# A change to a kernel

A Trainium2 kernel in raw Bass. Each change is traced through the code before it is run; then its result is given, and at the end why.

## The kernel

This version passes the check below. Parts that the changes do not touch are left out, as marked.

~~~python
from contextlib import ExitStack
import concourse.bass as bass
from concourse import mybir
ALU = mybir.AluOpType
ACT = mybir.ActivationFunctionType
AX = mybir.AxisListType
F32 = mybir.dt.float32
BF16 = mybir.dt.bfloat16
F32R = mybir.dt.float32r
U32 = mybir.dt.uint32
I32 = mybir.dt.int32
P = 128
HEADS = 16
SUB = 2 * HEADS
PARTS = 3
ROWS = 48
KROWS = ROWS + 2
CHUNK = 4
NCH = 2 * SUB // CHUNK
SLOT = 32
LAMBDA_INIT = 0.8
EPS = 1e-5
ROUTE_SCALE = 2.5
TOPK = 2
COMBINE_AT = (8, 13)
TURN_AT = (7, 12, 15)
class Step:
    def __init__(self, k, off, unroll=2):
        self.k, self.off, self.unroll = k, off, unroll
    def plus(self, n):
        return Step(self.k, self.off + n, self.unroll)
    def idx(self):
        return self.off if self.k is None else self.k * self.unroll + self.off
    def par(self):
        return self.off % 2
    def pair(self):
        return Step(self.k, self.off // 2, self.unroll // 2)
    def is_in(self, lo, hi):
        return self.k is not None or lo <= self.off < hi
def program(nc, x, ctxT, lq1, lk1, lq2, lk2, wqT, wkT, wvT, gate_wT, w_gu, w_dn, ws_gu, ws_dn, out):
    NB, _, D = x.shape
    NS = NB // 2
    T = NB * P
    E = gate_wT.shape[-1]
    NT = T // P + E
    E2 = TOPK * E
    REG = T + 2 * P
    N_FIRST = E // 2 * REG
    DK = D // P
    SHH = SUB // 2
    DH = D // HEADS
    HALF = DH // 2
    SW = 2 * P
    HID = w_dn.shape[0]
    VW = 2 * HEADS * SLOT
    RW = D + 4
    C_W, C_TOK = D, D + 2
    RING = 16
    assert NS % 2 == 0 and NB >= 28 and E == 16 and NT % 16 == 0 and E // 2 * REG < 1 << 24 and DK == 2
    assert HALF * SHH == P and HID == P and 2 * NT <= 512 and 4 * E <= 64
    x_g = x.rearrange("(g u) p d -> g p u d", u=2)
    stack_dram = nc.dram_tensor("stack_dram", (2, 2, 2 * PARTS, 2, 2, HALF, SHH, P), BF16, kind="Internal").ap()
    rows_dram = [nc.dram_tensor(f"rows_dram{k}", (N_FIRST, RW), F32, kind="Internal").ap() for k in range(TOPK)]
    out_g = out.rearrange("(g u) p d -> g p u d", u=2)
    out_rows = out.rearrange("b p d -> (b p) d")
    with ExitStack() as st:
        def sb(name, shape, dt=F32):
            return st.enter_context(nc.sbuf_tensor(name, shape, dt))
        def ps(name):
            return st.enter_context(nc.psum_tensor(name, [P, 512], F32))
        def sem(name):
            return st.enter_context(nc.semaphore(name))
# ... lines 73 to 76 left out
        tp_ps, gu_ps, hp_ps, eo_ps = st_ps, mx_ps, o_ps, ms_ps
        w_gu_sb = sb("w_gu_sb", [P, E, DK, 2 * HID])
        w_dn_sb = sb("w_dn_sb", [P, E, D])
        ws_gu_sb = sb("ws_gu_sb", [P, DK, 2 * HID])
        ws_dn_sb = sb("ws_dn_sb", [P, D])
        w_in = sb("w_in", [P, 3, DK, D])
        gw_sb = sb("gw_sb", [P, DK, E])
        stacks = sb("stacks", [P, max(4 * SHH * SW // 2, RING * RW)])
        tok = [stacks[:, i * RW:(i + 1) * RW] for i in range(RING)]
        def stack(n):
            return stacks.bitcast(BF16)[:, n * SHH * SW:(n + 1) * SHH * SW].rearrange("p (u j t) -> p u j t", u=2, j=SHH)
        q_st, k_st = [stack(0), stack(1)], [stack(2), stack(3)]
        prob = [sb(f"prob{i}", [P, 512]) for i in range(4)]
        qp = sb("qp", [P, PARTS, 512], BF16)
        kp = sb("kp", [P, PARTS, 512], BF16)
# ... lines 92 to 116 left out
        rowt = [sb(f"rowt{i}", [P, 2, RW]) for i in range(2)]
# ... lines 118 to 138 left out
        ez = sb("ez", [P, 2 * E, 2])
# ... lines 140 to 144 left out
        no_row = sb("no_row", [P, RW])
        base = sb("base", [P, 2, E2])
        pb = sb("pb", [P, 2, E2])
        hotp = sb("hotp", [P, 2, TOPK, E])
# ... lines 149 to 174 left out
        row_tab = sb("row_tab", [1, TOPK * NT], I32)
# ... lines 176 to 186 left out
        d_stk = [[sem(f"d_stk{u}{h}") for h in range(2)] for u in range(2)]
        d_m = [sem(f"d_m{i}") for i in range(2)]
        d_scat = [sem(f"d_scat{i}") for i in range(2)]
        d_pad = [sem(f"d_pad{k}") for k in range(TOPK)]
        d_out = [sem(f"d_out{i}") for i in range(2)]
        d_row = [sem(f"d_row{i}") for i in range(RING)]
        d_eo = [sem(f"d_eo{i}") for i in range(RING)]
        v_tab, p_tab, v_row, v_pad = sem("v_tab"), sem("p_tab"), sem("v_row"), sem("v_pad")
        p_tp, a_tp, p_gu, a_gate, v_hid = sem("p_tp"), sem("a_tp"), sem("p_gu"), sem("a_gate"), sem("v_hid")
        p_hp, a_hT, p_eo, v_res = sem("p_hp"), sem("a_hT"), sem("p_eo"), sem("v_res")
        g_ones, g_tok = sem("g_ones"), sem("g_tok")
        p_xT, p_v, p_q, p_k = sem("p_xT"), sem("p_v"), sem("p_q"), sem("p_k")
        p_hT, p_lg, p_pf, p_mT = sem("p_hT"), sem("p_lg"), sem("p_pf"), sem("p_mT")
        p_st, p_pv, p_mx, p_o, a_o = sem("p_st"), sem("p_pv"), sem("p_mx"), sem("p_o"), sem("a_o")
        p_su, p_sd = sem("p_su"), sem("p_sd")
        a_x, a_v, a_q, a_sh, a_dn = sem("a_x"), sem("a_v"), sem("a_q"), sem("a_sh"), sem("a_dn")
        a_k, a_n1, a_n2 = sem("a_k"), sem("a_n1"), sem("a_n2")
        a_h, a_e, a_mT, a_exp, a_lam = sem("a_h"), sem("a_e"), sem("a_mT"), sem("a_exp"), sem("a_lam")
        v_q, v_red, v_mx, v_s1, v_s2 = sem("v_q"), sem("v_red"), sem("v_mx"), sem("v_s1"), sem("v_s2")
        v_mxa, v_ps, v_zero, v_sg, v_sh = sem("v_mxa"), sem("v_ps"), sem("v_zero"), sem("v_sg"), sem("v_sh")
        v_bs, v_rl, v_cb, v_b1, v_b2, v_lam = sem("v_bs"), sem("v_rl"), sem("v_cb"), sem("v_b1"), sem("v_b2"), sem("v_lam")
        v_rt, v_hot, v_pf, v_pos = sem("v_rt"), sem("v_hot"), sem("v_pf"), sem("v_pos")
        g_set, a_qb, g_qs, g_kr, a_kb, g_ks = (sem("g_set"), sem("a_qb"), sem("g_qs"), sem("g_kr"), sem("a_kb"),
                                               sem("g_ks"))
        g_mxa, g_mx = sem("g_mxa"), sem("g_mx")
        g_att, g_x2, g_r1, g_r2, g_nb1, g_nb2 = (sem("g_att"), sem("g_x2"), sem("g_r1"), sem("g_r2"), sem("g_nb1"),
                                                 sem("g_nb2"))
        g_base, g_ve1, g_ve2 = sem("g_base"), sem("g_ve1"), sem("g_ve2")
        passed = sem("passed")
        SETUP = 30
        N_W = 10
        N_SPLIT = 3
        Q_RUNS, K_RUNS = ((0, 0, 3), (3, 0, 2), (5, 0, 1)), ((0, 0, 2), (2, 0, 2), (4, 0, 1), (5, 2, 1))
        PW_Q, PW_K = len(Q_RUNS) * 16, len(K_RUNS) * 16
        STK = 2 * 16
        MR = 2 * 16
        SCAT = 4 * 16
        TAB_COUNT, TAB_TILES, TAB_PAST = 3, 7, 15
        RT = 10
        first, lo, hi, end = -4, 4, NS - 6, NS + 2
        def wait(eng, sem, inc, s, j=0, last=None, plain=False):
            if s.k is None:
                v = inc * s.off + j
                if last is not None:
                    v = min(v, inc * last)
                if v > 0:
                    eng.wait_ge(sem, v)
            else:
                eng.wait_ge(sem, s.k * (s.unroll * inc) + (inc * s.off + j))
                if plain or eng.engine in (mybir.EngineType.SP, mybir.EngineType.Pool):
                    eng.sem_inc(passed, 1)
        def wait_par(eng, sems, inc, s, before=0):
            ring = len(sems)
            v = inc * (s.off // ring + 1) + before
            if s.k is None:
                if v > 0:
                    eng.wait_ge(sems[s.off % ring], v)
            else:
                eng.wait_ge(sems[s.off % ring], s.k * (inc * s.unroll // ring) + v)
                if eng.engine in (mybir.EngineType.SP, mybir.EngineType.Pool):
                    eng.sem_inc(passed, 1)
        def pipeline(eng, body, first, lo, hi, end, unroll):
            for it in range(first, lo):
                body(Step(None, it))
            with eng.Fori(0, (hi - lo) // unroll) as k:
                for off in range(unroll):
                    body(Step(k, lo + off, unroll))
            for it in range(hi, end):
                body(Step(None, it))
        def steps(eng, body):
            pipeline(eng, body, first, lo, hi, end, 2)
        N_ALL = TOPK * NT
        MID = NT - 16, NT + 16
        LAST = MID[1] + (N_ALL - 8 - MID[1]) // 16 * 16
        def tiles(eng, body):
            for j in range(-8, 16):
                body(Step(None, j))
            with eng.Fori(0, (MID[0] - 16) // 16) as k:
                for off in range(16):
                    body(Step(k, 16 + off, 16))
            for j in range(*MID):
                body(Step(None, j))
            with eng.Fori(0, (LAST - MID[1]) // 16) as k:
                for off in range(16):
                    body(Step(k, MID[1] + off, 16))
            for j in range(LAST, N_ALL + 2):
                body(Step(None, j))
        def load(eng, entry, most):
            return nc.values_load(entry, engines=(eng.engine,), min_val=0, max_val=most,
                                  skip_runtime_bounds_check_because="VectorE clamps the tables' entries")
        def pad_rows(eng, k, lo, hi):
            for e in range(k * E + lo, k * E + hi):
                r = load(eng, pad_tab[0:1, e:e + 1], N_FIRST - P)
                eng.dma_start(rows_dram[k][bass.ds(r, P), :], no_row[:, :]).then_inc(d_pad[k], 16)
        def rnd(ap):
            return ap.bitcast(F32R)
        split_w = [(w_in[:, n, :, :], w_hi[:, n, :, :], w_lo[:, n, :, :]) for n in range(3)]
        block = st.enter_context(nc.Block())
        @block.sync
        def _(sp):
# ... lines 287 to 293 left out
            for n, src in enumerate((lq1, lq2, lk1, lk2)):
                sp.dma_start(lam_in[:, n, :], src.partition_broadcast(P)).then_inc(d_w, 16)
            def put_parts(s, n, part, landed):
                for u in range(2):
                    for h in range(2):
                        wait(sp, d_stk[u][h], STK, s, -STK)
                for r, first, m in (Q_RUNS, K_RUNS)[n]:
                    sp.dma_start(stack_dram[s.par(), n, r:r + m].rearrange("r h u d j t -> (d j) (r h u) t"),
                                 part[:, first:first + m, :].rearrange("p r (v t) -> p (r v) t", t=P)).then_inc(landed, 16)
            def load_stacks(s, u, h):
                p = s.par()
                for n, buf in ((0, q_st[p]), (1, k_st[p])):
                    sp.dma_start(buf[64 * h:64 * h + ROWS, u, :, :].rearrange("p j t -> p (j t)"),
                                 stack_dram[p, n, :, h, u].rearrange("r d j t -> r d (j t)")).then_inc(d_stk[u][h], 16)
            def put_max(s, u):
                wait(sp, a_mT, 2, s, u + 1)
                for h in range(2):
                    row = 64 * h + ROWS
                    sp.dma_start(q_st[s.par()][row:row + 2, u, :, :],
                                 mxT[u][2 * SHH * h:2 * SHH * (h + 1), :]).then_inc(d_m[u], 16)
            def step(it):
                b, n2, xs, r = it.plus(1), it.plus(2), it.plus(4), it.plus(-2)
                p = it.par()
                if b.is_in(0, NS):
                    wait(sp, p_st, NCH, it)
                    wait(sp, p_mx, NCH, b)
                    load_stacks(b, 1, 1)
                    load_stacks(b, 1, 0)
                if n2.is_in(0, NS):
                    wait(sp, g_qs, 1, n2, 1)
                    put_parts(n2, 0, qp, d_qw)
                if it.is_in(0, NS):
                    put_max(it, 1)
                if n2.is_in(0, NS):
                    wait(sp, g_ks, 1, n2, 1)
                    put_parts(n2, 1, kp, d_kw)
                if xs.is_in(1, NS):
                    wait(sp, g_cl, 1, xs)
                    sp.dma_start(c_in[:, :, :],
                                 ctxT[bass.ds(xs.idx(), 1)].rearrange("g p k t -> (g p) k t")).then_inc(d_c, 16)
                if n2.is_in(0, NS):
                    wait(sp, p_st, NCH, it, NCH // 2)
                    wait(sp, p_mx, NCH, b, NCH // 2)
                    wait(sp, d_qw, PW_Q, n2, PW_Q)
                    wait(sp, d_kw, PW_K, n2, PW_K)
                    if n2.k is None and n2.off < 2:
                        sp.wait_ge(g_ones, n2.off + 1)
                    load_stacks(n2, 0, 1)
                    load_stacks(n2, 0, 0)
                if b.is_in(0, NS):
                    put_max(b, 0)
                if b.is_in(0, NS):
                    wait(sp, g_x2, 4, it, 0)
                    sp.dma_start(x_res[1 - p][:, :, :],
                                 x_g[bass.ds(b.idx(), 1)].rearrange("g p u d -> (g p) u d")).then_inc(d_res[1 - p], 16)
                if r.is_in(0, NS):
                    wait(sp, g_base, 1, r, 1)
                    sp.dma_start(out_g[bass.ds(r.idx(), 1)].rearrange("g p u d -> (g p) u d"),
                                 base_t[p][:, :, :]).then_inc(d_out[p], 16)
                if xs.plus(1).is_in(1, NS):
                    wait(sp, a_n1, 2, xs, 2)
                    sp.dma_start(x_in[:, :, :],
                                 x_g[bass.ds(xs.plus(1).idx(), 1)].rearrange("g p u d -> (g p) u d")).then_inc(d_x, 16)
                if it.k is None and 0 <= it.off < lo:
                    e = slice(it.off * E // lo, (it.off + 1) * E // lo)
                    sp.dma_start(w_gu_sb[:, e], w_gu[:, e]).then_inc(d_we, 16)
                    sp.dma_start(w_dn_sb[:, e, :], w_dn[:, e]).then_inc(d_we, 16)
            steps(sp, step)
            sp.wait_ge(v_pad, 1)
            pad_rows(sp, 0, 0, E // 2)
            sp.wait_ge(d_pad[0], 16 * E)
            for i in range(2):
                sp.wait_ge(d_scat[i], SCAT * (NS // 2))
            sp.wait_ge(v_row, 2)
            sp.wait_ge(p_st, NCH * NS)
            sp.wait_ge(p_mx, NCH * NS)
            def tile(j):
                t = j.plus(8)
                if t.is_in(0, N_ALL):
                    if t.k is None and t.off == RING:
                        pad_rows(sp, 1, 0, E)
                    if t.k is None and t.off == NT:
                        sp.wait_ge(d_pad[1], 16 * E)
                    wait_par(sp, d_eo, 16, t.plus(-RING))
                    r = load(sp, row_tab[0:1, bass.ds(t.idx(), 1)], N_FIRST - P)
                    sp.dma_start(tok[t.off % RING][:, :],
                                 rows_dram[t.off // NT][bass.ds(r, P), :]).then_inc(d_row[t.off % RING], 16)
            tiles(sp, tile)
            for i in range(RING):
                sp.wait_ge(d_eo[i], 16 * (N_ALL // RING))
        @block.tensor
        def _(pe):
            pe.wait_ge(d_w, 16 * N_W)
            pe.wait_ge(g_set, SETUP)
            pe.wait_ge(v_wl, N_SPLIT)
            M0, M1 = ms_ps
            OT, TO = o_ps
            def scores(s, k, i):
                u, c = divmod(k, NCH // 2)
                h, p, j = c // 4, s.par(), CHUNK * (c % 4) + i
                return pe.matmul(st_ps[k % 2][:, i * P:(i + 1) * P], k_st[p][64 * h:64 * h + KROWS, u, j, :],
                                 q_st[p][64 * h:64 * h + KROWS, u, j, :], start=True, stop=True)
            def maxima(s, k, i):
                u, c = divmod(k ^ 4, NCH // 2)
                h, p, j = c // 4, s.par(), CHUNK * (c % 4) + i
                return pe.matmul(mx_ps[k % 2][:, i * P:(i + 1) * P], q_st[p][64 * h:64 * h + ROWS, u, j, :],
                                 k_st[p][64 * h:64 * h + ROWS, u, j, :], start=True, stop=True)
# ... lines 401 to 438 left out
            def turn_max(s, u):
                wait(pe, (g_mx, v_mx)[u], 1, s, 1, plain=True)
                pe.transpose(TO.bitcast(BF16)[0:2 * SUB, 0:P], mxp[:, u, :, :, :].rearrange("p h r j -> p (h r j)"), identb[:, :]).then_inc(p_mT, 1)
            def turn(src, bank, done):
                for u in range(2):
                    for h in range(DK):
                        mm = pe.transpose(bank[:, h * SW + u * P:h * SW + (u + 1) * P], src[:, u, h * P:(h + 1) * P],
                                          ident[:, :])
                mm.then_inc(done, 1)
            def product(out_ps, still, moving, start, stop):
                pe.matmul(out_ps, rnd(still[0]), rnd(moving[0]), start=start, stop=False)
                pe.matmul(out_ps, rnd(still[0]), rnd(moving[1]), start=False, stop=False)
                return pe.matmul(out_ps, rnd(still[1]), rnd(moving[0]), start=False, stop=stop)
            def project(n, src, bank, m):
                for h in range(DK):
                    mm = product(bank[:, m * SW:(m + 1) * SW], [w[:, n, h, m * P:(m + 1) * P] for w in (w_hi, w_lo)],
                                 [c[:, h, :] for c in src], h == 0, h == DK - 1)
                return mm
            def value(s, u):
                for h in range(DK):
                    mm = product(M0[:, u * SW:(u + 1) * SW], [c[s.par()][:, h, u * P:(u + 1) * P] for c in (c_hi, c_lo)],
                                 [w[:, 2, h, :] for w in (w_hi, w_lo)], h == 0, h == DK - 1)
                return mm
            def gate_up(k):
                for h in range(DK):
                    mm = pe.matmul(M1[:, k * SW:(k + 1) * SW], ws_gu_sb[:, h, k * HID:(k + 1) * HID], h2T[:, h, :],
                                   start=(h == 0), stop=(h == DK - 1))
                return mm
            def logits():
                for u in range(2):
                    for h in range(DK):
                        mm = pe.matmul(M0[:, u * E:(u + 1) * E], h2T[:, h, u * P:(u + 1) * P], gw_sb[:, h, :],
                                       start=(h == 0), stop=(h == DK - 1))
                return mm
# ... lines 473 to 555 left out
            def step(it):
                b, d = it.plus(1), it.plus(-1)
                for k in range(NCH):
                    cur, prev = it.is_in(0, NS), k < 2 and d.is_in(0, NS)
                    if cur or prev or k >= 2:
                        if it.is_in(0, NS + (1 if k < 2 else 0)):
                            wait(pe, a_exp, NCH, it, k - 1)
                    both(it, b, k, cur, b.is_in(0, NS))
                    if k == 1 and prev:
                        attend(d, NCH - 2)
                    elif k % 2 and k > 1 and cur:
                        attend(it, k - 3)
                    side(it, k)
# ... lines 569 to 596 left out
            def expert_of(t):
                if (t.k is None, t.off) not in held:
                    held[t.k is None, t.off] = load(pe, expert_tab[0:1, bass.ds(t.idx(), 1)], E - 1)
                return held[t.k is None, t.off]
            def tile(j):
                t = j.plus(2)
                up = expert_of(t) if t.is_in(0, N_ALL) else None
                t = j.plus(-2)
                down = expert_of(t) if t.is_in(0, N_ALL) else None
                t = j.plus(4)
                if t.is_in(0, N_ALL):
                    wait_par(pe, d_row, 16, t)
                    wait(pe, a_tp, 1, t, -1)
                    for h in range(DK):
                        mm = pe.transpose(tp_ps[t.off % 2][:, h * P:(h + 1) * P], tok[t.off % RING][:, h * P:(h + 1) * P],
                                          ident[:, :])
                    mm.then_inc(p_tp, 1)
                t = j.plus(2)
                if t.is_in(0, N_ALL):
                    wait(pe, a_tp, 1, t, 1)
                    wait(pe, v_hid, 1, t, -1)
                    for h in range(DK):
                        mm = pe.matmul(gu_ps[t.off % 2][:, 0:2 * HID], rows_T[t.off % 4][:, h * P:(h + 1) * P],
                                       w_gu_sb[:, bass.ds(up, 1), h, :].rearrange("p e n -> p (e n)"), start=(h == 0),
                                       stop=(h == DK - 1))
                    mm.then_inc(p_gu, 1)
                t = j
                if t.is_in(0, N_ALL):
                    wait(pe, v_hid, 1, t, 1)
                    wait(pe, a_hT, 1, t, -1)
                    pe.transpose(hp_ps[t.off % 2][:, 0:P], hid[t.off % 4][:, :], ident[:, :]).then_inc(p_hp, 1)
                t = j.plus(-2)
                if t.is_in(0, N_ALL):
                    wait(pe, a_hT, 1, t, 1)
                    wait(pe, v_res, 1, t, -1)
                    pe.matmul(eo_ps[t.off % 2][:, 0:D], hid_T[t.off % 4][:, :],
                              w_dn_sb[:, bass.ds(down, 1), :].rearrange("p e n -> p (e n)"), start=True,
                              stop=True).then_inc(p_eo, 1)
            tiles(pe, tile)
        @block.scalar
        def _(act):
            M0, M1 = ms_ps
            TO = o_ps[1]
# ... lines 640 to 645 left out
            def copy_max(s, u):
                wait(act, p_mT, 2, s, u + 1)
                wait(act, d_m[u], MR, s)
                nc.scalar.activation(mxT[u][:, :], TO.bitcast(BF16)[0:2 * SUB, 0:P], ACT.Copy).then_inc(a_mT, 1)
            def norm(s, src, mv, nb, dst, g_nb, a_done):
                wait(act, g_nb, 2, s, 2)
                for u in range(2):
                    nc.scalar.activation(dst[:, u, :], src[:, u, :], ACT.Identity, bias=nb[:, u:u + 1],
                                         scale=mv[:, u, 1:2]).then_inc(a_done, 1)
# ... lines 655 to 661 left out
            def step(it):
                a, b, k2, d, xs, r = it.plus(3), it.plus(1), it.plus(2), it.plus(-1), it.plus(4), it.plus(-2)
                do_a, do_b, do_k, do_c, do_d, do_xs, do_r = (s.is_in(0, NS) for s in (a, b, k2, it, d, xs, r))
                for k in range(NCH):
# ... lines 666 to 718 left out
                    if k == 12 and do_d:
                        wait(act, p_hT, 1, d)
                        wait_par(act, d_scat, SCAT, d.plus(-2))
                        norm(d, x2[d.par()], mv2, nb2, rowt[d.par()][:, :, 0:D], g_nb2, a_n2)
                    if k == 13 and do_a:
# ... lines 724 to 732 left out
                        wait(act, d_kw, PW_K, a)
                        wait(act, g_kr, 1, a)
                        nc.scalar.activation(kp[:, 0, :], M0[:, :], ACT.Copy).then_inc(a_k, 1)
                        nc.scalar.activation(k_all[:, :], M0[:, :], ACT.Copy).then_inc(a_k, 1)
            steps(act, step)
            act.wait_ge(v_pad, 1)
            pad_rows(act, 0, E // 2, E)
            def tile(j):
                t = j.plus(4)
                if t.is_in(0, N_ALL):
                    wait(act, p_tp, 1, t, 1)
                    wait(act, p_gu, 1, t, -3)
                    nc.scalar.activation(rows_T[t.off % 4][:, :], tp_ps[t.off % 2][:, 0:D], ACT.Copy).then_inc(a_tp, 1)
                t = j.plus(2)
                if t.is_in(0, N_ALL):
                    wait(act, p_gu, 1, t, 1)
                    wait(act, v_hid, 1, t, -3)
                    nc.scalar.activation(gate[t.off % 4][:, :], gu_ps[t.off % 2][:, 0:HID], ACT.Silu).then_inc(a_gate, 1)
                t = j
                if t.is_in(0, N_ALL):
                    wait(act, p_hp, 1, t, 1)
                    wait(act, p_eo, 1, t, -3)
                    nc.scalar.activation(hid_T[t.off % 4][:, :], hp_ps[t.off % 2][:, 0:P], ACT.Copy).then_inc(a_hT, 1)
            tiles(act, tile)
        @block.vector
        def _(dve):
            v = nc.vector
            M0, M1 = ms_ps
            TO = o_ps[1]
# ... lines 762 to 784 left out
            def low(s, bank, a_done, high, out, v_done):
                wait(dve, a_done, 1, s, 1)
                v.tensor_tensor(rnd(out[:, :, :]), bank[:, :], high[:, :, :], ALU.subtract).then_inc(v_done, 1)
            def rest(s, bank, a_done, part, tmp, g_done, v_done):
                wait(dve, a_done, 1, s, 1)
                wait(dve, g_done, 1, s)
                v.tensor_tensor(tmp[:, :], bank[:, :], part[:, 0, :], ALU.subtract).then_inc(v_done, 1)
# ... lines 792 to 823 left out
            def shared_hidden(s):
                wait(dve, a_sh, 1, s, 1)
                v.scalar_tensor_tensor(sh_g[:, :], sh_t[:, :], 1.0, M1[:, 0:SW], ALU.add, ALU.mult).then_inc(v_sg, 1)
                wait(dve, v_sg, 1, s, 1)
                wait(dve, p_sd, 1, s)
                v.scalar_tensor_tensor(sh_h[:, :], sh_g[:, :], 0.5, M1[:, SW:2 * SW], ALU.mult, ALU.mult).then_inc(v_sh, 1)
# ... lines 830 to 847 left out
            def places(s):
# ... lines 849 to 852 left out
                wait(dve, p_pf, 1, s, 1)
                v.tensor_reduce(both, top[:, :, 0:TOPK], AX.X, ALU.add).then_inc(v_rt, 1)
                v.tensor_tensor(base[:, 1, :], base[:, 0, :], tot[:, 0, :], ALU.add).then_inc(v_ps, 1)
                wait(dve, v_rt, RT, s, 8)
                v.tensor_scalar(safe, both, 1e-20, None, ALU.add).then_inc(v_rt, 1)
                wait(dve, v_ps, 3, s, 1)
                v.tensor_tensor(place.rearrange("p (u e) -> p u e", u=2), place.rearrange("p (u e) -> p u e", u=2),
                                base[:, :, :], ALU.add).then_inc(v_ps, 1)
                wait(dve, v_rt, RT, s, 9)
                v.reciprocal(part, safe).then_inc(v_rt, 1)
                wait(dve, v_ps, 3, s, 2)
                v.tensor_tensor(base[:, 0, :], base[:, 1, :], tot[:, 1, :], ALU.add).then_inc(v_bs, 1)
                v.tensor_tensor(hotp[:, :, :, :].rearrange("p u k e -> p (u k e)"),
                                hot[:, :, :, :].rearrange("p u k e -> p (u k e)"), place, ALU.mult).then_inc(v_ps, 1)
                wait(dve, v_rt, RT, s, 10)
                v.scalar_tensor_tensor(row[:, :, C_W:C_W + TOPK], top[:, :, 0:TOPK], ROUTE_SCALE,
                                       part.unsqueeze(2).to_broadcast([P, 2, TOPK]), ALU.mult,
                                       ALU.mult).then_inc(v_pf, 1)
            def positions(s):
                wait(dve, v_ps, 3, s, 3)
                wait_par(dve, d_scat, SCAT, s.plus(-2))
                with nc.allow_low_precision(reason="one place among zeros, a whole number below 2**24"):
                    v.tensor_reduce(posi[s.par()][:, :, :], hotp[:, :, :, :], AX.X, ALU.add,
                                    apply_absolute_value=True).then_inc(v_pos, 1)
            def step(it):
                a, b, d, xs, r = it.plus(3), it.plus(1), it.plus(-1), it.plus(4), it.plus(-2)
                do_a, do_b, do_c, do_d, do_xs, do_r = (s.is_in(0, NS) for s in (a, b, it, d, xs, r))
                for k in range(NCH):
                    if do_b:
                        reduce_max(b, k)
                    if k == 0 and do_d:
                        combine(d, 2)
                    if k == 0 and do_a:
                        low(a, M1, a_x, x_hi, x_lo, v_x)
                    if k == 2 and do_xs:
                        wait(dve, d_x, 16, xs, 16)
                        stats(xs, x_in, bs1, mv1, v_b1, v_s1, a_n1)
                    if k == 5 and do_d:
                        combine(d, 3)
                    if k == 6 and do_r:
                        shared_hidden(r)
                    if k == 7 and do_r:
                        best_two(r)
                    if k in COMBINE_AT and do_c:
                        combine(it, COMBINE_AT.index(k))
                    if k == 8 and do_r:
                        choice(r)
                    if k == 9 and do_d:
                        wait(dve, g_x2, 4, d, 4)
                        stats(d, x2[d.par()], bs2, mv2, v_b2, v_s2, a_n2)
                    if k == 12 and do_r:
                        places(r)
                    if k == 12 and do_a:
                        rest(a, M1, a_q, qp, q_rest, g_qs, v_q)
                    if k == 13 and do_r:
                        positions(r)
            steps(dve, step)
            n_tab = [0]
            def tab(ins):
                ins.then_inc(v_tab, 1)
                n_tab[0] += 1
                dve.wait_ge(v_tab, n_tab[0])
# ... lines 915 to 940 left out
            dve.wait_ge(p_tab, 3)
            v.tensor_scalar(expert_tab[:, :], M0[0:1, 0:TOPK * NT], float(E - 1), None, ALU.min).then_inc(v_row, 1)
            tab(v.tensor_scalar(over[:, :], M0[0:1, 0:TOPK * NT], float(E), None, ALU.is_ge))
            tab(v.scalar_tensor_tensor(row_g[:, :].rearrange("p (k t) -> p k t", k=TOPK),
# ... lines 945 to 947 left out
            for k in range(TOPK):
                half = slice(k * NT, (k + 1) * NT)
                tab(v.scalar_tensor_tensor(row_d[:, half], row_f[:, half], pad_f[:, k * E:k * E + 1], over[:, half],
                                           ALU.subtract, ALU.mult))
            v.tensor_tensor(row_tab[:, :], row_f[:, :], row_d[:, :], ALU.subtract).then_inc(v_row, 1)
            def tile(j):
                t = j.plus(2)
                if t.is_in(0, N_ALL):
                    wait(dve, a_gate, 1, t, 1)
                    wait(dve, p_hp, 1, t, -3)
                    v.tensor_tensor(hid[t.off % 4][:, :], gate[t.off % 4][:, :], gu_ps[t.off % 2][:, HID:2 * HID],
                                    ALU.mult).then_inc(v_hid, 1)
                t = j.plus(-2)
                if t.is_in(0, N_ALL):
                    wait(dve, p_eo, 1, t, 1)
                    row, weight = tok[t.off % RING], C_W + t.off // NT
                    v.tensor_scalar(row[:, 0:D], eo_ps[t.off % 2][:, 0:D], row[:, weight:weight + 1], None,
                                    ALU.mult).then_inc(v_res, 1)
            tiles(dve, tile)
        @block.gpsimd
        def _(gp):
            g = nc.gpsimd
            n = 0
            for ins in ([g.memset(ident[:, :], 0.0), g.memset(identb[:, :], 0.0), g.memset(upper[:, :], 1.0),
                         g.memset(onesb[:, :], 1.0), g.memset(neghalf[:, :], -0.5), g.memset(no_row[:, :], 0.0),
                         g.memset(upto[:, :], 1.0), g.memset(of_k[:, 0:1], 0.0), g.memset(of_k[:, 1:2], 1.0),
                         g.memset(ez[:, :, 1], 1.0), g.memset(rowt[0][:, :, C_TOK + 1], 0.0), g.memset(rowt[1][:, :, C_TOK + 1], 0.0)]):
                ins.then_inc(g_set, 1)
                n += 1
            gp.wait_ge(g_set, n)
            for m, fill in ((ident, 1.0), (identb, 1.0)):
                g.affine_select(out=m[:, :], in_=m[:, :], compare_op=ALU.not_equal, fill=fill, base=0,
                                pattern=[[-1, P]], channel_multiplier=1)
            g.affine_select(out=upper[:, :], in_=upper[:, :], compare_op=ALU.is_gt, fill=0.0, base=0,
                            pattern=[[1, P]], channel_multiplier=-1).then_inc(g_set, 1)
            g.affine_select(out=upto[:, :], in_=upto[:, :], compare_op=ALU.is_ge, fill=0.0, base=0,
                            pattern=[[1, E2]], channel_multiplier=-1).then_inc(g_set, 1)
            g.memset(of_k[0:E, 0:1], 1.0).then_inc(g_set, 1)
            g.memset(of_k[0:E, 1:2], 0.0).then_inc(g_set, 1)
            gp.wait_ge(g_set, n + 4)
            g.memset(upto[0:E, E:E2], 0.0).then_inc(g_set, 1)
            g.iota(iota_e[:, :], pattern=[[1, E]], base=0, channel_multiplier=0,
                   allow_small_or_imprecise_dtypes=True).then_inc(g_set, 1)
            for m in (base[:, 0, :], first_pos):
                for k in range(TOPK):
                    g.iota(m[:, k * E:(k + 1) * E].rearrange("p (g b) -> p g b", b=2),
                           pattern=[[REG, E // 2], [REG - 1, 2]], base=0, channel_multiplier=0,
                           allow_small_or_imprecise_dtypes=True).then_inc(g_set, 1)
            for m, one, two in ((sign, 1, -1), (turn_r, -2, 2), (far_r, T + P, P)):
                g.iota(m[:, :].rearrange("p (g b) -> p g b", b=2), pattern=[[0, E], [two - one, 2]], base=one,
                       channel_multiplier=0, allow_small_or_imprecise_dtypes=True).then_inc(g_set, 1)
            g.iota(iota_t[:, :], pattern=[[1, NT]], base=0, channel_multiplier=0,
                   allow_small_or_imprecise_dtypes=True).then_inc(g_set, 1)
            g.iota(tile_row[:, :], pattern=[[P, NT]], base=0, channel_multiplier=0,
                   allow_small_or_imprecise_dtypes=True).then_inc(g_set, 1)
            for i in range(2):
                g.iota(rowt[i].bitcast(U32)[:, :, C_TOK], pattern=[[P, 2]], base=i * SW, channel_multiplier=1).then_inc(g_set, 1)
            g.iota(no_row.bitcast(U32)[:, C_TOK:C_TOK + 1], pattern=[[0, 1]], base=T,
                   channel_multiplier=0).then_inc(g_set, 1)
            assert n + 4 + 13 == SETUP - 1
            gp.wait_ge(g_set, SETUP - 1)
            g.tensor_tensor(base[:, 0, :], base[:, 0, :], sign[:, :], ALU.mult).then_inc(g_set, 1)
            for i in range(2):
                g.memset(k_st[i][:, :, :, :], -1.0).then_inc(g_ones, 1)
            gp.wait_ge(g_set, SETUP)
            def norm_terms(s, mv, nb, ve_n, v_s, g_ve, g_r, g_nb):
                wait(gp, v_s, 2, s, 2)
                g.tensor_scalar(ve_n[:, :], mv[:, :, 1], EPS, None, ALU.add).then_inc(g_ve, 1)
                wait(gp, g_ve, 1, s, 1)
                g.tensor_tensor(mv[:, :, 1], ve_n[:, :], neghalf[:, :], ALU.pow).then_inc(g_r, 1)
                wait(gp, g_r, 1, s, 1)
                for u in range(2):
                    g.tensor_scalar(nb[:, u:u + 1], mv[:, u, 0:1], mv[:, u, 1:2], -1.0, ALU.mult,
                                    ALU.mult).then_inc(g_nb, 1)
            def first_maxima(s):
                wait(gp, v_red, NCH, s, NCH // 2)
                wait(gp, p_mT, 2, s, -1)
                g.tensor_copy(mxp[:, 0, :, 0, :], mx[:, 0, :].rearrange("p (h j) -> p h j", h=2)).then_inc(g_mxa, 1)
                wait(gp, g_mxa, 1, s, 1)
                g.tensor_tensor(mxp[:, 0, :, 1, :], mx[:, 0, :].rearrange("p (h j) -> p h j", h=2), mxp[:, 0, :, 0, :], ALU.subtract).then_inc(g_mx, 1)
            def shared_add(s):
                wait(gp, a_dn, 1, s, 1)
                wait(gp, a_n2, 2, s, 2)
                wait(gp, g_x2, 4, s, 4)
                wait_par(gp, d_out, 16, s.plus(-2))
                g.tensor_tensor(base_t[s.par()][:, :, :], sh_o[:, :, :], x2[s.par()][:, :, :], ALU.add).then_inc(g_base, 1)
            def context_low(s):
                wait(gp, a_ch, 1, s, 1)
                g.tensor_tensor(rnd(c_lo[s.par()][:, :, :]), c_in[:, :, :], c_hi[s.par()][:, :, :], ALU.subtract).then_inc(g_cl, 1)
            def key_rest(s):
                wait(gp, a_k, 2, s, 2)
                wait(gp, g_ks, 1, s)
                g.tensor_tensor(k_rest[:, :], k_all[:, :], kp[:, 0, :], ALU.subtract).then_inc(g_kr, 1)
            def split(s, tmp, part, a_second, g_done):
                wait(gp, a_second, 1, s, 1)
                g.tensor_tensor(part[:, 2, :], tmp[:, :], part[:, 1, :], ALU.subtract).then_inc(g_done, 1)
# ... lines 1044 to 1059 left out
            def numbers(s):
                if s.k is not None or s.off >= 2:
                    ids = rowt[s.par()].bitcast(U32)[:, :, C_TOK]
                    g.tensor_scalar(ids, ids, 2 * SW, None, ALU.add).then_inc(g_tok, 1)
            def scatter(s, u, k):
                p = s.par()
                g.indirect_dma_start(rows_dram[k][:, :], bass.IndirectOffsetOnAxis(ap=posi[p][:, u, k:k + 1], axis=0),
                                     rowt[p][:, u, :], None).then_inc(d_scat[p], 16)
            def step(it):
                a, b, k2, d, xs, r = it.plus(3), it.plus(1), it.plus(2), it.plus(-1), it.plus(4), it.plus(-2)
                do_a, do_b, do_k, do_c, do_d, do_xs, do_r = (s.is_in(0, NS) for s in (a, b, k2, it, d, xs, r))
                if do_k:
                    key_rest(k2)
                if do_d:
                    residual(d, 2)
                if do_xs:
                    norm_terms(xs, mv1, nb1, ve1, v_s1, g_ve1, g_r1, g_nb1)
                if do_k:
                    split(k2, k_rest, kp, a_kb, g_ks)
                if do_d:
                    residual(d, 3)
                if do_a:
                    context_low(a)
                if do_b:
                    first_maxima(b)
                if do_d:
                    norm_terms(d, mv2, nb2, ve2, v_s2, g_ve2, g_r2, g_nb2)
                if do_r:
                    shared_add(r)
                    numbers(r)
                if do_c:
                    residual(it, 0)
                if do_a:
                    split(a, q_rest, qp, a_qb, g_qs)
                if do_r:
                    wait(gp, v_pos, 1, r, 1)
                    wait(gp, v_pf, 1, r, 1)
                    wait(gp, g_tok, 1, r, -1)
                    scatter(r, 0, 0)
                    scatter(r, 0, 1)
                if do_c:
                    residual(it, 1)
                if do_r:
                    scatter(r, 1, 0)
                    scatter(r, 1, 1)
            steps(gp, step)
            for i in range(2):
                gp.wait_ge(d_out[i], 16 * (NS // 2))
            def tile(j):
                t = j.plus(-2)
                if t.is_in(0, N_ALL):
                    if t.k is None and t.off == NT:
                        for i in range(RING):
                            gp.wait_ge(d_eo[i], 16 * (NT // RING))
                    row = tok[t.off % RING]
                    wait(gp, v_res, 1, t, 1)
                    g.indirect_dma_start(out_rows, bass.IndirectOffsetOnAxis(
                        ap=row.bitcast(U32)[:, C_TOK:C_TOK + 1], axis=0), row[:, 0:D], None,
                        bounds_check=T - 1, oob_is_err=False, compute_op=ALU.add).then_inc(d_eo[t.off % RING], 16)
            tiles(gp, tile)
def kernel(x, ctx_1024, L0_xattn_Wq, L0_xattn_Wk, L0_xattn_Wv, L0_xattn_lambda_q1, L0_xattn_lambda_q2,
           L0_xattn_lambda_k1, L0_xattn_lambda_k2, L0_ffn_gate_w, L0_ffn_w_gate, L0_ffn_w_up, L0_ffn_w_down,
           L0_ffn_ws_gate, L0_ffn_ws_up, L0_ffn_ws_down):
    import numpy as np
    import concourse.bacc as bacc
    from concourse.bass_utils import run_bass_kernel_spmd
    def contract_rows(w):
        w = np.asarray(w)
        return w.reshape(w.shape[0] // P, P, w.shape[1]).transpose(1, 0, 2)
    def dims_first(w):
        w = np.asarray(w).T
        return w.reshape(w.shape[0], 2, SUB // 2, -1).transpose(0, 1, 3, 2).reshape(w.shape)
    def features_first(c):
        b, t, f = np.asarray(c).shape
        return np.asarray(c).reshape(b // 2, 2, t, f // P, P).transpose(0, 4, 3, 1, 2).reshape(b // 2, P, f // P, 2 * t)
    wg, wu = np.asarray(L0_ffn_w_gate), np.asarray(L0_ffn_w_up)
    n_e, dim, hid = wg.shape
    gate_up = np.concatenate([wg, wu], axis=2).reshape(n_e, dim // P, P, 2 * hid).transpose(2, 0, 1, 3)
    down = np.asarray(L0_ffn_w_down).transpose(1, 0, 2)
    laid = {
        "x": x, "ctxT": features_first(ctx_1024), "lq1": L0_xattn_lambda_q1, "lk1": L0_xattn_lambda_k1, "lq2": L0_xattn_lambda_q2,
        "lk2": L0_xattn_lambda_k2, "wqT": contract_rows(dims_first(L0_xattn_Wq)),
        "wkT": contract_rows(dims_first(L0_xattn_Wk)), "wvT": contract_rows(np.asarray(L0_xattn_Wv).T),
        "gate_wT": contract_rows(np.asarray(L0_ffn_gate_w).T), "w_gu": gate_up, "w_dn": down,
        "ws_gu": contract_rows(np.concatenate([np.asarray(L0_ffn_ws_gate), np.asarray(L0_ffn_ws_up)], axis=1)),
        "ws_dn": L0_ffn_ws_down,
    }
    nc = bacc.Bacc("TRN2", target_bir_lowering=False, num_devices=1)
    arrays, args = {}, {}
    for name, a in laid.items():
        a = np.ascontiguousarray(a)
        arrays["in_" + name] = a
        args[name] = nc.dram_tensor("in_" + name, a.shape, mybir.dt.from_np(a.dtype), kind="ExternalInput").ap()
    out = nc.dram_tensor("out", x.shape, F32, kind="ExternalOutput").ap()
    program(nc, out=out, **args)
    r = run_bass_kernel_spmd(nc, [arrays], core_ids=[0])
    return r.results[0]["out"]
~~~

## The check

Each version is built for the chip and then run in the instruction-level simulator with its race detector on. The run must end, and the outputs must be finite and agree with the reference within bounds. A version can fail by a data race, a semaphore race, a deadlock, NaN or inf, wrong values, a read of memory that it has not written, or a refusal by the build. The simulator fills memory that was never written with NaN and refuses most reads of bytes that still belong to an earlier tile.

## Change 1, to the kernel above

~~~diff
--- before.py
+++ after.py
@@ -54,13 +54,16 @@
     HID = w_dn.shape[0]
     VW = 2 * HEADS * SLOT
     RW = D + 4
-    C_W, C_TOK = D, D + 2
+    C_W, C_TOK, C_NEXT = D, D + 2, D + 3
+    ROOM = D + RW
+    NOWHERE = 1 << 22
     RING = 16
-    assert NS % 2 == 0 and NB >= 28 and E == 16 and NT % 16 == 0 and E // 2 * REG < 1 << 24 and DK == 2
+    assert NS % 2 == 0 and NB >= 28 and E == 16 and NT % 16 == 0 and N_FIRST < NOWHERE and DK == 2
     assert HALF * SHH == P and HID == P and 2 * NT <= 512 and 4 * E <= 64
     x_g = x.rearrange("(g u) p d -> g p u d", u=2)
     stack_dram = nc.dram_tensor("stack_dram", (2, 2, 2 * PARTS, 2, 2, HALF, SHH, P), BF16, kind="Internal").ap()
     rows_dram = [nc.dram_tensor(f"rows_dram{k}", (N_FIRST, RW), F32, kind="Internal").ap() for k in range(TOPK)]
+    sums_dram = nc.dram_tensor("sums_dram", (N_FIRST, D), F32, kind="Internal").ap()
     out_g = out.rearrange("(g u) p d -> g p u d", u=2)
     out_rows = out.rearrange("b p d -> (b p) d")
     with ExitStack() as st:
@@ -81,8 +84,9 @@
         ws_dn_sb = sb("ws_dn_sb", [P, D])
         w_in = sb("w_in", [P, 3, DK, D])
         gw_sb = sb("gw_sb", [P, DK, E])
-        stacks = sb("stacks", [P, max(4 * SHH * SW // 2, RING * RW)])
-        tok = [stacks[:, i * RW:(i + 1) * RW] for i in range(RING)]
+        stacks = sb("stacks", [P, max(4 * SHH * SW // 2, RING * ROOM)])
+        part = [stacks[:, i * ROOM:i * ROOM + D] for i in range(RING)]
+        tok = [stacks[:, i * ROOM + D:(i + 1) * ROOM] for i in range(RING)]
         def stack(n):
             return stacks.bitcast(BF16)[:, n * SHH * SW:(n + 1) * SHH * SW].rearrange("p (u j t) -> p u j t", u=2, j=SHH)
         q_st, k_st = [stack(0), stack(1)], [stack(2), stack(3)]
@@ -190,6 +194,7 @@
         d_pad = [sem(f"d_pad{k}") for k in range(TOPK)]
         d_out = [sem(f"d_out{i}") for i in range(2)]
         d_row = [sem(f"d_row{i}") for i in range(RING)]
+        d_part = [sem(f"d_part{i}") for i in range(RING)]
         d_eo = [sem(f"d_eo{i}") for i in range(RING)]
         v_tab, p_tab, v_row, v_pad = sem("v_tab"), sem("p_tab"), sem("v_row"), sem("v_pad")
         p_tp, a_tp, p_gu, a_gate, v_hid = sem("p_tp"), sem("a_tp"), sem("p_gu"), sem("a_gate"), sem("v_hid")
@@ -205,7 +210,7 @@
         v_q, v_red, v_mx, v_s1, v_s2 = sem("v_q"), sem("v_red"), sem("v_mx"), sem("v_s1"), sem("v_s2")
         v_mxa, v_ps, v_zero, v_sg, v_sh = sem("v_mxa"), sem("v_ps"), sem("v_zero"), sem("v_sg"), sem("v_sh")
         v_bs, v_rl, v_cb, v_b1, v_b2, v_lam = sem("v_bs"), sem("v_rl"), sem("v_cb"), sem("v_b1"), sem("v_b2"), sem("v_lam")
-        v_rt, v_hot, v_pf, v_pos = sem("v_rt"), sem("v_hot"), sem("v_pf"), sem("v_pos")
+        v_rt, v_hot, v_pf, v_pos, v_next = sem("v_rt"), sem("v_hot"), sem("v_pf"), sem("v_pos"), sem("v_next")
         g_set, a_qb, g_qs, g_kr, a_kb, g_ks = (sem("g_set"), sem("a_qb"), sem("g_qs"), sem("g_kr"), sem("a_kb"),
                                                sem("g_ks"))
         g_mxa, g_mx = sem("g_mxa"), sem("g_mx")
@@ -213,7 +218,7 @@
                                                  sem("g_nb2"))
         g_base, g_ve1, g_ve2 = sem("g_base"), sem("g_ve1"), sem("g_ve2")
         passed = sem("passed")
-        SETUP = 30
+        SETUP = 29
         N_W = 10
         N_SPLIT = 3
         Q_RUNS, K_RUNS = ((0, 0, 3), (3, 0, 2), (5, 0, 1)), ((0, 0, 2), (2, 0, 2), (4, 0, 1), (5, 2, 1))
@@ -257,9 +262,9 @@
             pipeline(eng, body, first, lo, hi, end, 2)
         N_ALL = TOPK * NT
         MID = NT - 16, NT + 16
-        LAST = MID[1] + (N_ALL - 8 - MID[1]) // 16 * 16
+        LAST = MID[1] + (N_ALL - 10 - MID[1]) // 16 * 16
         def tiles(eng, body):
-            for j in range(-8, 16):
+            for j in range(-10, 16):
                 body(Step(None, j))
             with eng.Fori(0, (MID[0] - 16) // 16) as k:
                 for off in range(16):
@@ -368,7 +373,7 @@
             sp.wait_ge(p_st, NCH * NS)
             sp.wait_ge(p_mx, NCH * NS)
             def tile(j):
-                t = j.plus(8)
+                t = j.plus(10)
                 if t.is_in(0, N_ALL):
                     if t.k is None and t.off == RING:
                         pad_rows(sp, 1, 0, E)
@@ -378,6 +383,14 @@
                     r = load(sp, row_tab[0:1, bass.ds(t.idx(), 1)], N_FIRST - P)
                     sp.dma_start(tok[t.off % RING][:, :],
                                  rows_dram[t.off // NT][bass.ds(r, P), :]).then_inc(d_row[t.off % RING], 16)
+                t = j.plus(4)
+                if t.is_in(0, N_ALL) and t.off >= NT:
+                    if t.k is None and t.off == NT:
+                        for i in range(RING):
+                            sp.wait_ge(d_eo[i], 16 * (NT // RING))
+                    r = load(sp, row_tab[0:1, bass.ds(t.idx(), 1)], N_FIRST - P)
+                    sp.dma_start(part[t.off % RING][:, :],
+                                 sums_dram[bass.ds(r, P), :]).then_inc(d_part[t.off % RING], 16)
             tiles(sp, tile)
             for i in range(RING):
                 sp.wait_ge(d_eo[i], 16 * (N_ALL // RING))
@@ -874,6 +887,8 @@
                 with nc.allow_low_precision(reason="one place among zeros, a whole number below 2**24"):
                     v.tensor_reduce(posi[s.par()][:, :, :], hotp[:, :, :, :], AX.X, ALU.add,
                                     apply_absolute_value=True).then_inc(v_pos, 1)
+                    v.tensor_reduce(rowt[s.par()].bitcast(U32)[:, :, C_NEXT], hotp[:, :, 1, :], AX.X, ALU.add,
+                                    apply_absolute_value=True).then_inc(v_next, 1)
             def step(it):
                 a, b, d, xs, r = it.plus(3), it.plus(1), it.plus(-1), it.plus(4), it.plus(-2)
                 do_a, do_b, do_c, do_d, do_xs, do_r = (s.is_in(0, NS) for s in (a, b, it, d, xs, r))
@@ -960,9 +975,13 @@
                 t = j.plus(-2)
                 if t.is_in(0, N_ALL):
                     wait(dve, p_eo, 1, t, 1)
-                    row, weight = tok[t.off % RING], C_W + t.off // NT
-                    v.tensor_scalar(row[:, 0:D], eo_ps[t.off % 2][:, 0:D], row[:, weight:weight + 1], None,
-                                    ALU.mult).then_inc(v_res, 1)
+                    sums, weight = part[t.off % RING], tok[t.off % RING][:, C_W + t.off // NT:C_W + t.off // NT + 1]
+                    if t.off < NT:
+                        v.tensor_scalar(sums, eo_ps[t.off % 2][:, 0:D], weight, None, ALU.mult).then_inc(v_res, 1)
+                    else:
+                        wait_par(dve, d_part, 16, t, -16 * (NT // RING))
+                        v.scalar_tensor_tensor(sums, eo_ps[t.off % 2][:, 0:D], weight, sums, ALU.mult,
+                                               ALU.add).then_inc(v_res, 1)
             tiles(dve, tile)
         @block.gpsimd
         def _(gp):
@@ -971,7 +990,7 @@
             for ins in ([g.memset(ident[:, :], 0.0), g.memset(identb[:, :], 0.0), g.memset(upper[:, :], 1.0),
                          g.memset(onesb[:, :], 1.0), g.memset(neghalf[:, :], -0.5), g.memset(no_row[:, :], 0.0),
                          g.memset(upto[:, :], 1.0), g.memset(of_k[:, 0:1], 0.0), g.memset(of_k[:, 1:2], 1.0),
-                         g.memset(ez[:, :, 1], 1.0), g.memset(rowt[0][:, :, C_TOK + 1], 0.0), g.memset(rowt[1][:, :, C_TOK + 1], 0.0)]):
+                         g.memset(ez[:, :, 1], 1.0)]):
                 ins.then_inc(g_set, 1)
                 n += 1
             gp.wait_ge(g_set, n)
@@ -1002,9 +1021,10 @@
                    allow_small_or_imprecise_dtypes=True).then_inc(g_set, 1)
             for i in range(2):
                 g.iota(rowt[i].bitcast(U32)[:, :, C_TOK], pattern=[[P, 2]], base=i * SW, channel_multiplier=1).then_inc(g_set, 1)
-            g.iota(no_row.bitcast(U32)[:, C_TOK:C_TOK + 1], pattern=[[0, 1]], base=T,
-                   channel_multiplier=0).then_inc(g_set, 1)
-            assert n + 4 + 13 == SETUP - 1
+            for at, number in ((C_TOK, T), (C_NEXT, NOWHERE)):
+                g.iota(no_row.bitcast(U32)[:, at:at + 1], pattern=[[0, 1]], base=number,
+                       channel_multiplier=0).then_inc(g_set, 1)
+            assert n + 4 + 14 == SETUP - 1
             gp.wait_ge(g_set, SETUP - 1)
             g.tensor_tensor(base[:, 0, :], base[:, 0, :], sign[:, :], ALU.mult).then_inc(g_set, 1)
             for i in range(2):
@@ -1093,6 +1113,7 @@
                     split(a, q_rest, qp, a_qb, g_qs)
                 if do_r:
                     wait(gp, v_pos, 1, r, 1)
+                    wait(gp, v_next, 1, r, 1)
                     wait(gp, v_pf, 1, r, 1)
                     wait(gp, g_tok, 1, r, -1)
                     scatter(r, 0, 0)
@@ -1108,14 +1129,16 @@
             def tile(j):
                 t = j.plus(-2)
                 if t.is_in(0, N_ALL):
-                    if t.k is None and t.off == NT:
-                        for i in range(RING):
-                            gp.wait_ge(d_eo[i], 16 * (NT // RING))
-                    row = tok[t.off % RING]
+                    sums, row = part[t.off % RING], tok[t.off % RING].bitcast(U32)
                     wait(gp, v_res, 1, t, 1)
-                    g.indirect_dma_start(out_rows, bass.IndirectOffsetOnAxis(
-                        ap=row.bitcast(U32)[:, C_TOK:C_TOK + 1], axis=0), row[:, 0:D], None,
-                        bounds_check=T - 1, oob_is_err=False, compute_op=ALU.add).then_inc(d_eo[t.off % RING], 16)
+                    if t.off < NT:
+                        g.indirect_dma_start(sums_dram[:, :], bass.IndirectOffsetOnAxis(
+                            ap=row[:, C_NEXT:C_NEXT + 1], axis=0), sums, None,
+                            bounds_check=N_FIRST - 1, oob_is_err=False).then_inc(d_eo[t.off % RING], 16)
+                    else:
+                        g.indirect_dma_start(out_rows, bass.IndirectOffsetOnAxis(
+                            ap=row[:, C_TOK:C_TOK + 1], axis=0), sums, None,
+                            bounds_check=T - 1, oob_is_err=False, compute_op=ALU.add).then_inc(d_eo[t.off % RING], 16)
             tiles(gp, tile)
 def kernel(x, ctx_1024, L0_xattn_Wq, L0_xattn_Wk, L0_xattn_Wv, L0_xattn_lambda_q1, L0_xattn_lambda_q2,
            L0_xattn_lambda_k1, L0_xattn_lambda_k2, L0_ffn_gate_w, L0_ffn_w_gate, L0_ffn_w_up, L0_ffn_w_down,
~~~

### Trace

**Step 1. The hunks, in order.**
- Constants: `C_NEXT = D + 3`, `ROOM = D + RW`, `NOWHERE = 1 << 22`, a changed assert, and the DRAM tensor `sums_dram` of (N_FIRST, D).
- `stacks` is resized; 16 slots each hold `part` (D floats) and then `tok` (RW floats).
- New semaphores are `d_part[16]` and `v_next`; `SETUP` goes from 30 to 29.
- `tiles` starts at -10, and `LAST` uses 10.
- SP: `tok` loads run at j+10. From tile NT a `part` load runs at j+4, after a wait on all `d_eo`.
- DVE `positions`: a second reduce writes column C_NEXT of `rowt`.
- DVE `tile`: the result goes to `part`; the second half also adds the old `part`.
- Pool setup: two `rowt` memsets go, and `no_row` gets C_NEXT.
- Pool `step`: a wait on `v_next`.
- Pool `tile`: the first half scatters to `sums_dram`, the second half adds to `out`. The `d_eo` wait moves to SP.

**Step 2. Layout.** With D=256, RW=260 and ROOM=516. The stacks need 4·16·256/2 = 8192 floats and the ring needs 16·516 = 8256, so growth is 64 floats, 256 bytes per partition. The total cannot be formed from the printed allocations. Slot 0 is `part` 0:256 and `tok` 256:516; slot 15 ends at 8256. The slots are disjoint. The four bf16 stacks use 16384 of 16512 elements, so their slices remain in range.

**Step 3. Name shadowing.** Does another `part` hide the list? `put_parts`, `rest` and `split` take it as a parameter. `places` uses `part` from an omitted assignment, so its scope is not visible. The verdict does not rest on it.

**Step 4. Setup count.** Memsets are now 10 and the next group gives 4. After that come upto 1, iota_e 1, base/first_pos 4, sign group 3, iota_t and tile_row 2, rowt 2, no_row 2: 15, so 29 increments precede the multiply. The assert computes 10+4+14 = 28 = SETUP-1 and holds. The old code had 12+4+14 = 30 against a wait for 29. The slack of one is therefore the old slack, and the wait for 28 leaves out only the last `no_row` iota. The multiply reads `base` and `sign`, whose iotas lie well before that. `no_row` is next read by `pad_rows`, whose SP and ACT callers wait for `v_pad`. Its readers come after the whole step pipeline, long after Pool has issued and completed later work that those steps wait for. No new ordering gap is seen.

**Step 5. Column C_NEXT.** Who writes it now that the memsets are gone? The reduce takes `hotp[:, :, 1, :]`, [P,2,16], to [P,2] in a 4-byte column, after `wait(dve, v_ps, 3, s, 3)`. `wait_par(dve, d_scat, SCAT, s.plus(-2))` precedes it, so the old scatters have finished reading this buffer. Pool waits for `v_next` before all four scatters. ACT writes 0:D and `numbers` writes C_TOK, so no columns overlap. It equals `posi` for k=1, the row of the second choice. The reduce is inside `allow_low_precision`. This closes.

**Step 6. Tile bounds.** The inputs' size is not printed; take NB=32, the smallest value that satisfies the asserts. NT=48, N_ALL=96, MID=(32,64), LAST=64+(22//16)·16=80. The first static range reaches t=0 at j=-10. The loop 16..31 has `tok` tiles 26..41, below 48. The loop 64..79 has `tok` tiles up to 89, below 96. The tail 80..97 finishes t=j-2 at 95. In that first loop the `part` tile is at most 35, so `t.off >= NT` is rightly false; in the second it is at least 68. The one-off conditions fall at j=6, 38 and 44, all static.

**Step 7. Could SP's all-`d_eo` wait hang?** At j=44 SP has loaded `tok` up to tile 54 and waits for every `d_eo` at 48. Tile 47 goes through DVE at j=49. PE then needs transposes up to tile 53, which is loaded. DVE first waits for `d_part` at tile 48, j=50, after tile 47's `v_res`. Pool's tile 47 scatter needs no later tile. The chain ends and SP proceeds; no cycle.

**Step 8. `d_part` values and slot reuse.** Tile 48 waits for 16·(3+1)-48 = 16 on slot 0; tile 64 waits for 32. In the second loop, tile 78 with k=0 uses slot 14: 16·5-48 = 32, its second load. For reuse, SP's `wait_par(sp, d_eo, 16, t.plus(-RING))` at the `tok` load precedes both loads of that slot. In the first half the DVE write of `part` follows that load through `d_row`, PE and `p_eo`. The use of old stack bytes is covered by SP's `p_st` and `p_mx` waits. This closes.

**Step 9. Scatter ordering and bounds.** All first-half scatters complete before any `sums_dram` load, as the Trainium skill's DMA page requires: the dependent DMA waits for the full completion count. Real C_NEXT values are unique, and padding uses 4194304, above N_FIRST-1 = 34815, so `bounds_check` drops it. `out` receives one addition per token, after the `d_out` waits. On DVE, `scalar_tensor_tensor` has one PSUM tensor input, one SBUF tensor input and an SBUF scalar; the Trainium skill's PSUM page allows at most one PSUM tensor input. It is legal.

**Step 10. Who writes each row that the new load reads?** The load is `sums_dram[bass.ds(r, P), :]`, all 128 rows from r. The only writer of `sums_dram` is the first-half scatter, at C_NEXT. That index is a real token's second-choice row, or NOWHERE for padding, which is dropped. So exactly T=4096 rows are written. The second half loads 48·128 = 6144 row places. `row_tab` sends spare tiles to rows of padding, and partly filled tiles contain rows beyond an expert's tokens. `pad_rows` fills such rows in `rows_dram[0]` and `rows_dram[1]`, but nothing fills them in `sums_dram`.

Could the loaded tiles avoid them? No: 48 tiles over 4096 tokens cannot all be full without repetition, and the overflow tiles are subtracted back to `pad_f`, which marks padding. The new load therefore reads never-written DRAM on every schedule.

**Step 11. Does dropping the rows at the end save it?** Those rows carry C_TOK=T, and `bounds_check=T - 1` discards them, so `out` would stay finite. The read comes earlier, however: the DMA takes unwritten bytes, which the simulator holds as NaN, and `scalar_tensor_tensor` then adds them to zero, giving NaN. Zero weight does not cancel an added NaN. The check counts a read of unwritten memory as a failure by itself.

**Step 12. Weighing.** Waits, counts, slot reuse and the pipeline shift close. The certain fault is the `sums_dram` load of padding rows, first possible at tile NT or the first partial tile after it. NaN in DVE's sum is its consequence and comes second. A pass remains possible only if unwritten DRAM rows are tolerated until discarded. The forecast is a read of never-written memory.

Verdict before the run: it reads memory that it has not written, or goes out of bounds (chance of passing: 14 in 100).

### Result

The version produced NaN or inf.

~~~text
NonfiniteError: sums_dram has 28672 nan elements, 87.5%
~~~

## Trying a fix

Step 10 found this fault. The message's 28672 NaN elements, 87.5% of 32768, are 112 of the 128 rows by D=256 in one `sums_dram` load; 16 rows were scattered. A repair must zero the padding rows at `pad_tab`'s second half, ahead of every scatter and load.

~~~diff
--- before.py
+++ after.py
@@ -280,8 +280,9 @@
             return nc.values_load(entry, engines=(eng.engine,), min_val=0, max_val=most,
                                   skip_runtime_bounds_check_because="VectorE clamps the tables' entries")
-        def pad_rows(eng, k, lo, hi):
+        def pad_rows(eng, k, lo, hi, dst=None):
+            dst = rows_dram[k] if dst is None else dst
             for e in range(k * E + lo, k * E + hi):
                 r = load(eng, pad_tab[0:1, e:e + 1], N_FIRST - P)
-                eng.dma_start(rows_dram[k][bass.ds(r, P), :], no_row[:, :]).then_inc(d_pad[k], 16)
+                eng.dma_start(dst[bass.ds(r, P), :], no_row[:, 0:dst.shape[-1]]).then_inc(d_pad[k], 16)
         def rnd(ap):
             return ap.bitcast(F32R)
@@ -373,4 +374,6 @@
             sp.wait_ge(p_st, NCH * NS)
             sp.wait_ge(p_mx, NCH * NS)
+            pad_rows(sp, 1, 0, E, sums_dram)
+            sp.wait_ge(d_pad[1], 16 * E)
             def tile(j):
                 t = j.plus(10)
@@ -379,5 +382,5 @@
                         pad_rows(sp, 1, 0, E)
                     if t.k is None and t.off == NT:
-                        sp.wait_ge(d_pad[1], 16 * E)
+                        sp.wait_ge(d_pad[1], 32 * E)
                     wait_par(sp, d_eo, 16, t.plus(-RING))
                     r = load(sp, row_tab[0:1, bass.ds(t.idx(), 1)], N_FIRST - P)
~~~

The padding rows that complete `rows_dram[1]` now become zeros in `sums_dram`. SP waits for 16·E before its first tile load, so every scatter follows through `d_row`, PE, DVE and `v_res`. Later padding raises `d_pad[1]` to 32·E, and the wait at NT matches. No buffer or semaphore is added. The remaining risk is a fault of the second half, such as a race or wrong sums, that the early NaN stop hid. Chance of passing: 84 in 100.

The patched version passed the check.

The run confirms that zeroed padding rows in `sums_dram` end the NaN read; the patched version was not run on a chip. It ends the reported read, but by the code it changes only values that are discarded later, so it quiets the check and leaves `out` as it was. That `pad_tab` marks the padding rows, apart from the scattered ones, rests on left-out lines. "A repair must zero the padding rows" "ahead of every scatter and load" asks too much: the zeros must precede the loads, which the wait at NT secures. The early `sp.wait_ge(d_pad[1], 16 * E)` likely orders more than needed; no run tested the patch without it.

## Why change 1 failed

The rule, from the check and the message, is that a transfer may not take DRAM bytes still at their NaN fill, even bytes that are dropped later. Before the change whole tiles came only from `rows_dram`, whose padding rows `pad_rows` fills, with `d_pad` waits ahead of their loads.

On a chip the old bytes would stay in their own partitions. The rows they reach hold C_TOK = T, which `bounds_check=T - 1` discards. By the code, then, only the checker objects, and the zeros make defined what was thrown away anyway (chip not run).

The trace in hindsight. The trace found the cause, but the class was not the reported one: the forecast put the unwritten read first and NaN second, while the run reported the read as NaN in `sums_dram`. Step 10 decided it; its remark on overflow tiles rested partly on left-out lines.

Step 8 is wrong in "In the second loop, tile 78 with k=0". On VectorE t = j - 2, so j = 64 to 79 gives tiles 62 to 77, and tile 78 comes at j = 80 in the static tail. Its value of 32 stands.

Step 11 followed the NaN into `scalar_tensor_tensor`. The message names `sums_dram` itself, so the check likely fired before that sum. The result settles step 12's doubt: unwritten rows discarded later are not tolerated. The patched version's pass shows no second fault behind the first.

To carry over. When a scatter fills a new DRAM buffer by index and whole tiles are later loaded from it, check that every padding row of those tiles has a writer too, even if the rows are discarded afterwards.
